# A change to a kernel

A Trainium2 kernel in raw Bass. Each change is traced through the code before it is run; then its result is given, and at the end why.

## The inputs

From the reference program:

~~~python
kernel_name = 'mk_audio_tower_d1_tok_audfeat256_r4_011a84'
~~~

The reference program's inputs, by name, type and shape:

~~~text
x: float32 [8, 375, 64]
L0_tok_l_in_w: float32 [192, 64]
L0_tok_l_in_b: float32 [192]
L0_tok_l_out_w: float32 [64, 64]
L0_tok_l_out_b: float32 [64]
L0_tok_ln1_g: float32 [64]
L0_tok_ln1_b: float32 [64]
L0_tok_ff_w1: float32 [256, 64]
L0_tok_ff_b1: float32 [256]
L0_tok_ff_w2: float32 [64, 256]
L0_tok_ff_b2: float32 [64]
L0_tok_ln2_g: float32 [64]
L0_tok_ln2_b: float32 [64]
L0_tok_m_in_w: float32 [192, 64]
L0_tok_m_in_b: float32 [192]
L0_tok_m_out_w: float32 [64, 64]
L0_tok_m_out_b: float32 [64]
L0_attn_W_Q: float32 [64, 64]
L0_attn_W_K: float32 [64, 64]
L0_attn_W_V: float32 [64, 64]
L0_ffn_Wq_pk: float32 [64, 512]
L0_ffn_pk_keys: float32 [2, 64, 8, 32]
L0_ffn_Wq: float32 [64, 512]
L0_ffn_keys_table: float32 [32768, 64]
L0_ffn_values_table: float32 [32768, 64]
L0_ffn_Wo: float32 [512, 64]
~~~

## The kernel

This version passes the check below. Parts that the changes do not touch are left out, as marked.

~~~python
from contextlib import ExitStack
import concourse.bass as bass
from concourse import mybir
import numpy as np
ALU = mybir.AluOpType
ACT = mybir.ActivationFunctionType
AX = mybir.AxisListType
F32 = mybir.dt.float32
F32R = mybir.dt.float32r
F16 = mybir.dt.float16
BF16 = mybir.dt.bfloat16
B, L, D = 8, 375, 64
NPAIR = B // 2
KSIZE = 32
LOUT = L - KSIZE + 1
NF = L // 2 + 1
S = NF + 1
# ... lines 18 to 23 left out
TT = ((0, 128), (128, 128), (256, 88))
NT = len(TT)
DFF = 4 * D
NKEY = 64
TOPK = 16
DKEY = 32
NCH = NKEY * NKEY // 128
NCAND = 100
NEG = -3.0e38
FAR = -30000.0
DELTA = 5e-7
CONST = {}
# ... lines 36 to 72 left out
def token_mixer(nc, ps, hT, const, weight, bias, epst, cst, wts, bia, consts, xrows, xcols, weights, biases):
    with ExitStack() as ctx:
        def sb(name, shape, dt=F32):
            return ctx.enter_context(nc.sbuf_tensor(name, shape, dt))
        def sem(name):
            return ctx.enter_context(nc.semaphore(name))
# ... lines 79 to 92 left out
        Z = sb("Z", [95, 4, 4])
# ... lines 94 to 113 left out
        s_const, s_dft, s_sel, s_x, s_xT, s_w = sem("s_const"), sem("s_dft"), sem("s_sel"), sem("s_x"), sem("s_xT"), sem("s_w")
        dft_done, sq_done, power_done, amp_done = sem("dft_done"), sem("sq_done"), sem("power_done"), sem("amp_done")
        last_done, src_done = sem("last_done"), sem("src_done")
        qk_mm, v_mm, q_ready, k_ready, v_ready = sem("qk_mm"), sem("v_mm"), sem("q_ready"), sem("k_ready"), sem("v_ready")
        qz_ready, score_done, max_done, ebias_done = sem("qz_ready"), sem("score_done"), sem("max_done"), sem("ebias_done")
        exp_done, ptr_done, pt0_ready, pt1_ready = sem("exp_done"), sem("ptr_done"), sem("pt0_ready"), sem("pt1_ready")
        rz_ready, pn_ready, pv_done, oT_ready = sem("rz_ready"), sem("pn_ready"), sem("pv_done"), sem("oT_ready")
        proj_mm, res_done = sem("proj_mm"), sem("res_done")
        mean_mm, cen_done, sqr_done, var_mm, rstd_done, norm_done, ln_done = (
            sem("mean_mm"), sem("cen_done"), sem("sqr_done"), sem("var_mm"), sem("rstd_done"), sem("norm_done"), sem("ln_done"))
        ff1_mm, relu_done, ff2_mm = sem("ff1_mm"), sem("relu_done"), sem("ff2_mm")
        kv2_mm, q2_mm, kv2_ready, q2_ready, q2z_ready = sem("kv2_mm"), sem("q2_mm"), sem("kv2_ready"), sem("q2_ready"), sem("q2z_ready")
        s2_mm, soft2, p2_mm, p2T_ready, o2_mm, om_done, o2_ready, tau_mm = (
            sem("s2_mm"), sem("soft2"), sem("p2_mm"), sem("p2T_ready"), sem("o2_mm"), sem("om_done"), sem("o2_ready"), sem("tau_mm"))
        plus_done, tau_step, win_step, tsum_step, mix_done = sem("plus_done"), sem("tau_step"), sem("win_step"), sem("tsum_step"), sem("mix_done")
        zero_done, vz_zeroed, kp_ready, vz_ready, log_done = sem("zero_done"), sem("vz_zeroed"), sem("kp_ready"), sem("vz_ready"), sem("log_done")
# ... lines 130 to 133 left out
        with nc.Block() as block:
# ... lines 135 to 148 left out
            def _(pool):
# ... lines 150 to 168 left out
                with pool.Fori(0, NPAIR // 2) as pp:
                    for par in range(2):
                        p = pp * 2 + par
                        following = (p + 1) % NPAIR
                        for t in range(8):
                            n = QT[t // 4][1]
                            pool.wait_ge(rz_ready, 8 * p + t + 1)
                            nc.gpsimd.tensor_tensor(P[0:n, t % 4, :, :], P[0:n, t % 4, :, :],
                                                    rz[0:n, t % 4, :, None].to_broadcast([n, 4, S]), ALU.mult).then_inc(pn_ready, 1)
# ... lines 178 to 319 left out
            def _(act):
# ... lines 321 to 341 left out
                def exponentials(t):
                    hf, n = t % 2, QT[t // 4][1]
                    for j in range(4):
                        a = nc.scalar.activation(P[0:n, t % 4, j, :], ps[0:n, 2 * hf + j // 2, (j % 2) * S:(j % 2 + 1) * S],
                                                 ACT.Exp, bias=ebias[0:n, hf, j:j + 1], scale=DH ** -0.5,
                                                 accum_out=Z[0:n, t % 4, j:j + 1])
# ... lines 348 to 351 left out
                with act.Fori(0, NPAIR) as p:
                    def copy_turned(t):
                        act.wait_ge(ptr_done, 8 * p + t + 1)
                        nc.scalar.activation(PT[:, t % 2, 1, :], ps[0:95, 5, 0:380], ACT.Copy).then_inc(pt1_ready, 1)
# ... lines 356 to 385 left out
                nc.scalar.activation(s2[:, :], ps[:, 7, 0:S], ACT.Exp, bias=m2[:, 1:2], scale=DH ** -0.5,
                                     accum_out=z2[:, 0:1]).then_inc(soft2, 1)
# ... lines 388 to 392 left out
            def _(dve):
                V = nc.vector
                def layer_norm(k, gain, shift):
                    for g in range(2):
                        dve.wait_ge(mean_mm, 2 * k + g + 1)
                        V.tensor_tensor(cen[:, two[g], :], x1[:, two[g], :], bank2(g), ALU.subtract).then_inc(cen_done, 1)
                    for g in range(2):
                        dve.wait_ge(rstd_done, 2 * k + g + 1)
                        V.scalar_tensor_tensor(sqr[:, two[g], :], cen[:, two[g], :], gain, rstd[:, two[g], :], ALU.mult, ALU.mult).then_inc(norm_done, 1)
                        dve.wait_ge(norm_done, 2 * k + g + 1)
                        V.tensor_scalar(x1[:, two[g], :], sqr[:, two[g], :], shift, None, ALU.add).then_inc(ln_done, 1)
# ... lines 404 to 406 left out
                for p in range(NPAIR):
                    dve.wait_ge(sq_done, p + 1)
                    V.tensor_tensor(amp[:, p, :], sq[:, p, 0:NF], sq[:, p, NF:2 * NF], ALU.add).then_inc(power_done, 1)
# ... lines 410 to 412 left out
                V.tensor_tensor(src[:, :, :], src[:, :, :], const("pe")[:, None, :].to_broadcast([128, NPAIR, S]), ALU.add).then_inc(src_done, 1)
                dve.wait_ge(s_w, 32)
                for g in range(2):
                    dve.wait_ge(qk_mm, 3 + g)
                    V.tensor_scalar(kT[:, two[g], :], bank2(6 + g), bias("bk1"), None, ALU.add).then_inc(k_ready, 1)
                def row_max(k, t):
                    hf, n = t % 2, QT[t // 4][1]
                    dve.wait_ge(score_done, k + 1)
                    V.tensor_reduce(negmax[0:n, hf, :].rearrange("p (b h) -> p b h", b=2),
                                    ps[0:n, 2 * hf:2 * hf + 2, 0:2 * S].rearrange("p b (h k) -> p b h k", h=2),
                                    AX.X, ALU.max, negate=True).then_inc(max_done, 1)
                    dve.wait_ge(max_done, k + 1)
                    V.tensor_scalar(ebias[0:n, hf, :], negmax[0:n, hf, :], DH ** -0.5, None, ALU.mult).then_inc(ebias_done, 1)
                def mask_queries(par, p, b2):
                    q = qT[:, p:p + 1, :] if isinstance(p, int) else qT[:, bass.ds(p, 1), :]
                    V.tensor_tensor(qz[:, par, b2, :, :], q.to_broadcast([128, H, S]),
                                    const("batch_head")[:, H * b2:H * b2 + H, None].to_broadcast([128, H, S]), ALU.mult).then_inc(qz_ready, 1)
# ... lines 430 to 433 left out
                row_max(1, 1)
                with dve.Fori(0, NPAIR // 2) as pp:
                    for par in range(2):
                        p = pp * 2 + par
                        def copy_turned(t):
                            dve.wait_ge(ptr_done, 8 * p + t + 1)
                            V.tensor_copy(PT[:, t % 2, 0, :], ps[0:95, 4, 0:380]).then_inc(pt0_ready, 1)
                        for t in range(8):
# ... lines 442 to 444 left out
                            row_max(8 * p + (t + 2), (t + 2) % 8)
                            if t >= 1:
                                copy_turned(t - 1)
                            if t in (1, 3):
                                mask_queries(1 - par, (p + 1) % NPAIR, t // 2)
                        copy_turned(7)
                for g in range(2):
                    dve.wait_ge(proj_mm, g + 1)
                    V.scalar_tensor_tensor(x1[:, two[g], :], bank2(4 + g), bias("bo1"), src[:, two[g], :], ALU.add, ALU.add).then_inc(res_done, 1)
                layer_norm(0, bias("g1"), bias("b1"))
                for g in range(2):
                    dve.wait_ge(ff2_mm, 2 * g + 2)
                    V.scalar_tensor_tensor(x1[:, two[g], :], bank2(4 + g), bias("fb2"), x1[:, two[g], :], ALU.add, ALU.add).then_inc(res_done, 1)
                layer_norm(1, bias("g2"), bias("b2"))
                dve.wait_ge(q2_mm, 1)
                V.tensor_scalar(q2[:, :], ps[:, 6, 0:NPAIR], bias("bq2"), None, ALU.add).then_inc(q2_ready, 1)
                dve.wait_ge(q2_ready, 1)
                dve.wait_ge(zero_done, 3)
                V.tensor_tensor(q2z[:, :, 0:2 * H], q2[:, :, None].to_broadcast([128, NPAIR, 2 * H]),
                                const("batch_head")[:, None, :].to_broadcast([128, NPAIR, 2 * H]), ALU.mult).then_inc(q2z_ready, 1)
                dve.wait_ge(s2_mm, 1)
                V.tensor_reduce(m2[:, 0:1], ps[:, 7, 0:S], AX.X, ALU.max, negate=True).then_inc(soft2, 1)
                dve.wait_ge(soft2, 1)
                V.tensor_scalar(m2[:, 1:2], m2[:, 0:1], DH ** -0.5, None, ALU.mult).then_inc(soft2, 1)
# ... lines 469 to 471 left out
                V.tensor_scalar(s2[:, :], s2[:, :], z2[:, 1:2], None, ALU.mult).then_inc(soft2, 1)
# ... lines 473 to 476 left out
                V.tensor_tensor(om[:, :, :], ps[:, 5, 0:2 * H * NPAIR].rearrange("p (a h) -> p a h", a=NPAIR),
                                const("batch_head")[:, None, :].to_broadcast([128, NPAIR, 2 * H]), ALU.mult).then_inc(om_done, 1)
                dve.wait_ge(om_done, 1)
                V.tensor_reduce(o2[:, :], om[:, :, :], AX.X, ALU.add).then_inc(o2_ready, 1)
                dve.wait_ge(o2_ready, 1)
                V.tensor_scalar(o2[:, :], o2[:, :], bias("bv2"), None, ALU.add).then_inc(o2_ready, 1)
                dve.wait_ge(tau_mm, 1)
                V.tensor_scalar(sp[:, 0, :], ps[:, 2, 0:NPAIR], bias("bo2"), None, ALU.add).then_inc(plus_done, 1)
# ... lines 485 to 487 left out
                V.scalar_tensor_tensor(sp[:, 2, :], sp[:, 1, :], 2.0, sp[:, 0, :], ALU.mult, ALU.subtract).then_inc(plus_done, 1)
                dve.wait_ge(plus_done, 5)
                V.tensor_tensor(sp[:, 5, :], sp[:, 4, :], sp[:, 1, :], ALU.add).then_inc(plus_done, 1)
                dve.wait_ge(plus_done, 6)
                V.tensor_scalar(sp[:, 6, :], sp[:, 5, :], 0.1, 0.01, ALU.mult, ALU.max).then_inc(plus_done, 1)
                dve.wait_ge(plus_done, 7)
                V.tensor_scalar(tau[:, 0, :], sp[:, 6, :], 1.0, None, ALU.min).then_inc(tau_step, 1)
                for k in range(5):
                    n = 1 << k
                    dve.wait_ge(tau_step, k + 1)
                    if k < 4:
                        V.tensor_tensor(tau[:, k + 1, :], tau[:, k, :], tau[:, k, :], ALU.mult).then_inc(tau_step, 1)
                    if k == 0:
                        V.tensor_scalar(tsum[:, 0, :], tau[:, 0, :], 1.0, None, ALU.add).then_inc(tsum_step, 1)
                    else:
                        dve.wait_ge(tsum_step, k)
                        V.scalar_tensor_tensor(tsum[:, k, :], tau[:, k, :], 1.0, tsum[:, k - 1, :], ALU.add, ALU.mult).then_inc(tsum_step, 1)
# ... lines 505 to 508 left out
                    for p in range(NPAIR):
                        V.scalar_tensor_tensor(win[:, k % 2, p, 0:width], frm[:, p, 0:width], tau[:, k, p:p + 1],
                                               frm[:, p, n:n + width], ALU.mult, ALU.add).then_inc(win_step, 1)
# ... lines 512 to 515 left out
                for p in range(NPAIR):
                    V.tensor_scalar(hT[:, p, :], win[:, 0, p, 0:LOUT], tsum[:, 5, p:p + 1], None, ALU.mult).then_inc(mix_done, 1)
def retention(nc, ps, hT, x2T, epst, const, weight):
    with ExitStack() as ctx:
        def sb(name, shape, dt=F32):
            return ctx.enter_context(nc.sbuf_tensor(name, shape, dt))
        def sem(name):
            return ctx.enter_context(nc.semaphore(name))
# ... lines 524 to 529 left out
        rv = sb("r_v", [128, NT, NPAIR * 128])
        dec = sb("r_dec", [128, 2, NT, LOUT])
        mean_mm, cen_done, sqr_done, var_mm, log_done, rlog_done, ln_done = (
            sem("r_mean_mm"), sem("r_cen"), sem("r_sqr"), sem("r_var_mm"), sem("r_log"), sem("r_rstd"), sem("r_ln"))
        raw_mm, raw_ready, rot_mm, cos_done, sin_done, rot_ready = (
            sem("r_raw_mm"), sem("r_raw_ready"), sem("r_rot_mm"), sem("r_cos"), sem("r_sin"), sem("r_rot"))
        v_mm, v_ready, score_mm, dec_ready, ret_mm, ret_done = (
            sem("r_v_mm"), sem("r_v_ready"), sem("r_score_mm"), sem("r_dec"), sem("r_ret_mm"), sem("r_ret"))
        def flat(a):
            return a.rearrange("p a s -> p (a s)")
        with nc.Block() as block:
            @block.tensor
            def _(pe):
# ... lines 543 to 569 left out
                def scores(b):
                    p, rows = b // 2, slice(64 * (b % 2), 64 * (b % 2) + 64)
                    pe.wait_ge(rot_ready, NPAIR + p + 1)
                    if b == 0:
                        pe.wait_ge(v_ready, NT)
                        pe.wait_ge(sin_done, 2 * NPAIR)
                    if b >= 2:
                        pe.wait_ge(dec_ready, NT * (b - 1))
# ... lines 578 to 580 left out
                def mix(b):
                    p, b2 = b // 2, b % 2
                    pe.wait_ge(dec_ready, NT * (b + 1))
                    if b >= 2:
                        pe.wait_ge(ret_done, b - 1)
                    for t, (t0, n) in enumerate(TT):
                        mm = nc.tensor.matmul(ps[64 * b2:64 * b2 + 64, 6 + b2, t0:LOUT],
                                              rv[0:n, t, 128 * p + 64 * b2:128 * p + 64 * b2 + 64],
                                              dec[0:n, b2, t, 0:LOUT - t0], start=(t == 0), stop=(t == NT - 1))
# ... lines 590 to 618 left out
            def _(pool):
                for w in range(2):
                    for p in range(NPAIR):
# ... lines 622 to 624 left out
                        nc.gpsimd.tensor_tensor(rcos[:, p, :], raw[:, w, p, :], const("cos"), ALU.mult).then_inc(cos_done, 1)
            @block.vector
            def _(dve):
                V = nc.vector
                def layer_norm(k):
                    for p in range(NPAIR):
                        dve.wait_ge(mean_mm, NPAIR * k + p + 1)
                        V.tensor_tensor(cen[:, p, :], hT[:, p, :], ps[:, p, 0:LOUT], ALU.subtract).then_inc(cen_done, 1)
                    for p in range(NPAIR):
                        dve.wait_ge(rlog_done, NPAIR * k + p + 1)
                        V.tensor_tensor(x2T[:, p, :], cen[:, p, :], rstd[:, p, :], ALU.mult).then_inc(ln_done, 1)
                layer_norm(0)
                for w in range(2):
                    for p in range(NPAIR):
                        dve.wait_ge(rot_mm, NPAIR * w + p + 1)
                        dve.wait_ge(cos_done, NPAIR * w + p + 1)
                        V.tensor_tensor(raw[:, w, p, :], ps[:, 4 * w + p, 0:LOUT], const("sin"), ALU.mult).then_inc(sin_done, 1)
                        dve.wait_ge(sin_done, NPAIR * w + p + 1)
                        V.tensor_tensor(rqk[:, w, p, :], raw[:, w, p, :], rcos[:, p, :], ALU.add).then_inc(rot_ready, 1)
                def decay(b):
                    for t, (t0, n) in enumerate(TT):
                        dve.wait_ge(score_mm, NT * b + t + 1)
                        if b >= 2:
                            dve.wait_ge(ret_mm, b - 1)
                        V.tensor_tensor(dec[0:n, b % 2, t, 0:LOUT - t0], ps[0:n, 3 * (b % 2) + t, 0:LOUT - t0],
                                        const("decay")[0:n, 0:LOUT - t0], ALU.mult).then_inc(dec_ready, 1)
                def add(b):
                    rows = slice(64 * (b % 2), 64 * (b % 2) + 64)
                    dve.wait_ge(ret_mm, b + 1)
                    V.tensor_tensor(hT[rows, b // 2, :], hT[rows, b // 2, :], ps[rows, 6 + b % 2, 0:LOUT], ALU.add).then_inc(ret_done, 1)
                for b in range(B):
                    decay(b)
                    if b >= 1:
                        add(b - 1)
                add(B - 1)
                layer_norm(1)
def product_key_attention(nc, ps, hT, x2T, const, pkw, wq, wo, tables, out):
    with ExitStack() as ctx:
        def sb(name, shape, dt=F32):
            return ctx.enter_context(nc.sbuf_tensor("k_" + name, shape, dt))
        def sem(name):
# ... lines 666 to 672 stand in the diff
        NPART = 2 * NSPLIT // 8
        FIRST_ROW = (2, 6)
        RING, SPLIT_RING = 8, 4
        LEAD = 5
        MID0, MID1 = 6, 7
# ... lines 678 to 689 left out
        y = sb("y", [128, B, NT, D])
        xs = sb("xs", [64, LOUT])
        xq = sb("xq", [64, 2, LOUT])
        sS = sb("sS", [128, NT, 2, NKEY])
        rp = sb("rp", [128, NT, 2, NKEY])
        top = sb("top", [128, NT, 2, TOPK])
        cand = sb("cand", [128, NT, NCAND])
# ... lines 697 to 703 stand in the diff
        gain = sb("gain", [128, 2, NT])
        aS = sb("aS", [128, NT, 5, 32])
        spl = sb("spl", [128, NT, 5, 2, 32], F16)
        X = sb("X", [128, 2, 4, LOUT], F16)
        W = sb("W", [128, RING, 2, LOUT])
# ... lines 709 to 712 left out
        vw = sb("vw", [128, NT, D])
        qT = sb("qT", [128, 2, LOUT])
        P = sb("P", [128, NT, LOUT])
        nmax = sb("nmax", [128, NT])
        zz = sb("zz", [128, NT])
        rz = sb("rz", [128, NT])
        PT = sb("PT", [128, NT, LOUT])
        s_tab, tab_high_ready, tab_low_ready = [sem("s_tab0"), sem("s_tab1")], sem("tab_high_ready"), sem("tab_low_ready")
        high_done, low_done = sem("high_done"), sem("low_done")
        s_load, s_wo, s_out, passed = sem("s_load"), sem("s_wo"), sem("s_out"), sem("passed")
# ... lines 723 to 731 stand in the diff
        gains_mm, gains_ready, kv_ready, vw_mm, vw_ready, q_mm, qT_ready = (
            sem("gains_mm"), sem("gains_ready"), sem("kv_ready"), sem("vw_mm"), sem("vw_ready"), sem("q_mm"), sem("qT_ready"))
        s_mm, nmax_done, p_done, rz_ready, pn_ready, pt_mm, pt_ready, pt1_ready = (
            sem("s_mm"), sem("nmax_done"), sem("p_done"), sem("prz_ready"), sem("pn_ready"), sem("ppt_mm"),
            sem("ppt_ready"), sem("pt1_ready"))
        y_mm, y_done = sem("y_mm"), sem("y_done")
        AHEAD = {q_mm: 1, gain_ready: 1, main_done: 8, y_done: 1}
        def ahead(s):
            return AHEAD[s]
        def wait_alone(eng, s, value):
            eng.wait_ge(s, value)
            eng.sem_inc(passed, 1)
# ... lines 744 to 748 left out
        def part_of(t, slot, pair, half):
            if isinstance(pair, int):
                at = (2 * pair + half) * NPART
                return t[:, slot, at:at + NPART, :]
            return t[:, slot, bass.ds(pair * (2 * NPART) + half * NPART, NPART), :]
        def rows_of(slot, pair, half):
            first = FIRST_ROW[half]
            if isinstance(pair, int):
                return tab[:, slot, 8 * pair + first:8 * pair + first + NPART, :]
            return tab[:, slot, bass.ds(pair * 8 + first, NPART), :]
        def score_area(t, pj):
            return ((4 + pj, 0), (4 + pj, 128), (MID1, 0))[t]
        def rounds(eng, body):
            with eng.Fori(0, H // 2) as hh:
                for slot in range(2):
                    body.head(hh, slot)
                    with eng.Fori(0, NPAIR) as pair:
                        for par in range(2):
                            g = hh * 8 + pair + 4 * slot
                            i = hh * 16 + pair * 2 + (8 * slot + par)
                            body.item(i, slot, par, g, pair)
        with nc.Block() as block:
            @block.sync
            def _(sync):
# ... lines 773 to 788 left out
                for n in range(1, 3):
                    wait_alone(sync, sim_mm, n)
                    sync.dma_start(xs[:, :], x2T[64 * (n % 2):64 * (n % 2) + 64, n // 2, :]).then_inc(xs_ready, 16)
                class Body:
# ... lines 793 to 798 left out
                    def item(i, slot, par, g, pair):
# ... lines 800 to 802 left out
                        sync.dma_start(xq[:, par, :], tokens(par, pair + 1)).then_inc(xq_ready, 16)
                        wait_alone(sync, sim_mm, i + 3)
                        sync.dma_start(xs[:, :], tokens(1 - par, pair + (1 + par))).then_inc(xs_ready, 16)
                rounds(sync, Body)
                sync.wait_ge(xq_ready, 16 * (H * B + 2))
                sync.wait_ge(xs_ready, 16 * (H * B + 2))
            @block.tensor
            def _(pe):
                mm_, tr_ = nc.tensor.matmul, nc.tensor.transpose
                eye = const("eye")
                def similarities(n, par, head):
                    if isinstance(n, int) and n == 0:
                        pe.wait_ge(tok_ready, 1)
                    else:
                        if not isinstance(n, int):
                            pe.wait_ge(x_ready, n * 2 - 2)
                        wait_alone(pe, xs_ready, n * 16)
# ... lines 820 to 822 left out
                    mm.then_inc(sim_mm, 1)
                def turn_scores(n, r):
                    if r == 0:
                        pe.wait_ge(low_step, n + 1)
                        pe.wait_ge(sim_ready, n + 2)
# ... lines 828 to 835 left out
                def log_weights(i, par, d):
                    for k in range(2):
                        c = 2 * d + k
                        mm = mm_(ps[:, 2 * (d % 2) + k, 0:LOUT], sel[:, (c // 8) % 2, c % 8, :], X[:, par, c // 8, :], start=True, stop=True)
# ... lines 840 to 861 left out
                def spread_gains(i, pj):
                    pe.wait_ge(y_done, i + ahead(y_done))
                    pe.wait_ge(gain_ready, i + ahead(gain_ready))
                    for t, (t0, m) in enumerate(TT):
                        mm = tr_(ps[:, MID1, t0:t0 + m], gain[0:m, pj, t:t + 1].to_broadcast([m, 128]), eye[0:m, 0:m])
# ... lines 867 to 895 left out
                def attention_output(i):
                    pe.wait_ge(pt_ready, i + 1)
                    pe.wait_ge(pt1_ready, i + 1)
                    for t, (t0, m) in enumerate(TT):
                        for kt, (k0, kn) in enumerate(TT[:t + 1]):
                            mm = mm_(ps[0:m, MID1, 64 * t:64 * t + 64], PT[0:kn, kt, t0 - k0:t0 - k0 + m], vw[0:kn, kt, :],
                                     start=(kt == 0), stop=(kt == t))
                    mm.then_inc(y_mm, 1)
# ... lines 904 to 921 left out
                pe.wait_ge(y_ready0, NT)
# ... lines 923 to 931 left out
                class Body:
# ... lines 933 to 937 left out
                    def item(i, slot, par, g, pair):
                        nj = 1 - par
                        for d in range(NDC):
# ... lines 941 to 945 left out
                            else:
                                if d + LEAD == NDC:
                                    pe.wait_ge(x_ready, i * 2 + 3)
                                log_weights(i + 1, nj, d + LEAD - NDC)
                            table_sum(i, slot, par, d)
                            if d == 1:
                                spread_gains(i, nj)
                            if d == 5:
                                queries(i, slot, par, nj)
                                project_values(i, g // 4 if par else ((g + 31) // 4) % 8)
                            if d == 6:
                                similarities(i + 2, par, (g + 1) // 4)
                            if d == 7:
# ... lines 959 to 970 stand in the diff
                project_values(n, H - 1)
                attention_scores(n, 1, last=True)
                turn_probabilities(n, 1)
                attention_output(n)
            @block.scalar
            def _(act):
                A = nc.scalar.activation
                def copy_similarities(n):
                    act.wait_ge(sim_mm, n + 1)
                    if not isinstance(n, int) or n > 0:
                        act.wait_ge(a_ready, n * 2)
                    A(sS[:, 0:2, :, :], ps[:, MID0, 0:256], ACT.Copy)
                    A(sS[0:88, 2, :, :], ps[0:88, MID0, 256:384], ACT.Copy).then_inc(sim_ready, 1)
# ... lines 984 to 990 stand in the diff
                    A(spl[:, :, :, 0, :], aS[:, :, :, :], ACT.Copy).then_inc(high_ready, 1)
                def copy_turned(n, par, r):
                    act.wait_ge(x_mm, n * 2 + (r + 1))
                    A(X[:, par, 2 * r:2 * r + 2, :], ps[:, MID0, :].bitcast(F16)[:, 0:2 * LOUT], ACT.Copy).then_inc(x_ready, 1)
                def exponentials(i, d):
# ... lines 996 to 1002 left out
                def table_high(slot, loads, pair, half):
                    act.wait_ge(s_tab[slot], loads * 32)
                    o, rows = part_of(tab_high, slot, pair, half), rows_of(slot, pair, half)
                    A(o, rows, ACT.Copy).then_inc(tab_high_ready, 1)
# ... lines 1007 to 1016 left out
                def probabilities(i, pj, t):
                    act.wait_ge(nmax_done, i * 3 + 3)
                    m, (bank, c0) = TT[t][1], score_area(t, pj)
                    A(P[0:m, t, 0:TT[t][0] + m], ps[0:m, bank, c0:c0 + TT[t][0] + m], ACT.Exp, bias=nmax[0:m, t:t + 1],
                      accum_out=zz[0:m, t:t + 1]).then_inc(p_done, 1)
                def copy_turned_probabilities(i):
                    act.wait_ge(pt_mm, i + 1)
                    A(PT[:, 0, :], ps[:, MID1, 0:LOUT], ACT.Copy)
                    A(PT[0:88, 2, 0:88], ps[0:88, MID1, LOUT:LOUT + 88], ACT.Copy).then_inc(pt_ready, 1)
# ... lines 1026 to 1036 left out
                high_part(0)
                for pair in range(NPAIR):
                    for half in range(2):
                        table_high(0, 1, pair, half)
                copy_similarities(1)
                copy_turned(0, 0, 0)
                copy_turned(0, 0, 1)
# ... lines 1044 to 1047 left out
                        weights_high(0, d)
                class Body:
                    @staticmethod
                    def head(hh, slot):
                        pass
                    @staticmethod
# ... lines 1054 to 1063 stand in the diff
                                exponentials(i + 1, d + LEAD - NDC)
                            if (d + LEAD - 2) % NDC in SPLITS:
                                if d + LEAD - 2 < NDC:
                                    weights_high(i, d + LEAD - 2)
                                else:
# ... lines 1069 to 1092 stand in the diff
                copy_projected_values(n)
                for t in range(NT):
                    probabilities(n, 1, t)
                copy_turned_probabilities(n)
                act.wait_ge(y_done, n + 1 + ahead(y_done))
                for t, (t0, m) in enumerate(TT):
                    act.dma_start(out[:, t0:t0 + m, :].rearrange("b t d -> t b d"), y[0:m, :, t, :]).then_inc(s_out, 16)
                act.wait_ge(s_out, 16 * NT)
            @block.gpsimd
            def _(pool):
                G = nc.gpsimd
# ... lines 1104 to 1119 stand in the diff
                                    spl[:, :, :, 0, :], ALU.subtract).then_inc(low_step, 1)
                def weights_low(i, d):
                    q = split_at(d)
                    pool.wait_ge(high_done, i * NSPLIT + (q + 1))
                    G.tensor_tensor(W_low[:, q % SPLIT_RING, :, :], W[:, d % RING, :, :], W_high[:, q % SPLIT_RING, :, :].bitcast(F32),
                                    ALU.subtract).then_inc(low_done, 1)
                def table_low(slot, head, pair, half):
                    pool.wait_ge(tab_high_ready, head * 8 + (pair * 2 + (half + 1)))
# ... lines 1128 to 1137 stand in the diff
                class Body:
                    @staticmethod
                    def head(hh, slot):
                        pass
                    @staticmethod
                    def item(i, slot, par, g, pair):
                        for d in range(NDC):
                            if d == 1:
                                centre_second(i + 1)
# ... lines 1147 to 1152 stand in the diff
                                    weights_low(i, d + LEAD - 2)
                                else:
# ... lines 1155 to 1162 stand in the diff
                V = nc.vector
                def halves_max(n, second):
                    if second:
                        wait_alone(dve, top_step, n * STEPS + 12)
                    else:
                        wait_alone(dve, sim_ready, n + 1)
                    for t, (t0, m) in enumerate(TT):
                        for p in range(2):
                            o = top[0:m, t, p, 8:16] if second else top[0:m, t, p, 0:8]
                            V.max(o, (rp if second else sS)[0:m, t, p, :]).then_inc(top_step, 1)
                def halves_drop(n, p):
# ... lines 1174 to 1221 stand in the diff
                                           ALU.is_ge, ALU.mult).then_inc(w_done, 1)
                def scale_sums(i, pj):
                    dve.wait_ge(gains_ready, i + 1)
                    dve.wait_ge(main_done, i * NDC + ahead(main_done))
                    V.tensor_tensor(kv[:, :], ps[:, 4 + pj, 0:LOUT], gains[:, :], ALU.mult).then_inc(kv_ready, 1)
                def row_max(i, pj):
                    dve.wait_ge(s_mm, i + 1)
                    for t, (t0, m) in enumerate(TT):
                        bank, c0 = score_area(t, pj)
                        V.tensor_reduce(nmax[0:m, t:t + 1], ps[0:m, bank, c0:c0 + t0 + m], AX.X, ALU.max, negate=True).then_inc(nmax_done, 1)
                def row_sum(i):
                    dve.wait_ge(p_done, i * 3 + 3)
                    V.reciprocal(rz[:, :], zz[:, :]).then_inc(rz_ready, 1)
                def copy_turned_probabilities(i, pj):
                    dve.wait_ge(pt_mm, i + 1)
                    V.tensor_copy(PT[:, 1, 0:216], ps[:, 4 + pj, 0:216]).then_inc(pt1_ready, 1)
                def add_output(i, b):
                    dve.wait_ge(y_mm, i + 1)
                    for t, (t0, m) in enumerate(TT):
                        o = y[0:m, b, t, :] if isinstance(b, int) else y[0:m, bass.ds(b, 1), t, :].rearrange("p a d -> p (a d)")
                        a = V.scalar_tensor_tensor(o, ps[0:m, MID1, 64 * t:64 * t + 64], rz[0:m, t:t + 1], o, ALU.mult, ALU.add)
# ... lines 1243 to 1250 left out
                V.memset(top[:, 2, :, :], 0.0).then_inc(zeroed, 1)
                V.memset(gain[:, :, :], 0.0).then_inc(zeroed, 1)
                V.memset(zz[:, :], 1.0).then_inc(zeroed, 1)
                cast(sel[:, :, :, :].rearrange("p w c m -> p (w c m)"), "sel")
                cast(eye16[:, :], "eye")
# ... lines 1256 to 1276 stand in the diff
                for pair in range(NPAIR):
                    for half in range(2):
                        V.tensor_tensor(part_of(tab_low, 0, pair, half), rows_of(0, pair, half),
                                        part_of(tab_high, 0, pair, half).bitcast(F32), ALU.subtract).then_inc(tab_low_ready, 1)
                halves(1)
                class Body:
                    @staticmethod
                    def head(hh, slot):
                        pass
                    @staticmethod
# ... lines 1287 to 1292 stand in the diff
                                weights(i + 1, d + LEAD - 1 - NDC)
# ... lines 1294 to 1299 stand in the diff
                            if d == 3:
                                threshold(i + 1)
                            if d == 4:
                                scale_sums(i, nj)
# ... lines 1304 to 1329 stand in the diff
                scale_sums(n, 1)
                row_max(n, 1)
                row_sum(n)
                copy_turned_probabilities(n, 1)
                add_output(n, B - 1)
def _constants():
    c = np.zeros((128, NCONST), np.float32)
    def put(name, a):
        lo, hi = CONST[name]
        a = np.asarray(a, np.float64 if a.dtype == np.float64 else np.float32)
        c[:a.shape[0], lo:hi] = a.reshape(a.shape[0], -1)
# ... lines 1341 to 1424 left out
~~~

## The check

Each version is built for the chip and then run in the instruction-level simulator with its race detector on. The run must end, and the outputs must be finite and agree with the reference within bounds. A version can fail by a data race, a semaphore race, a deadlock, NaN or inf, wrong values, a read of memory that it has not written, or a refusal by the build. The simulator fills memory that was never written with NaN and refuses most reads of bytes that still belong to an earlier tile. The race detector takes semaphore waits and drains, with what follows from them, as order. Queue order serves between TensorE's matmuls and transposes, except in the row-tile case below; on another engine it does not order a compute instruction's write after an earlier compute instruction's read, whatever the distance. It also counts as data races, when nothing orders them, two engines on one PSUM bank and 32-partition quadrant, reads included; two matmuls from different row tiles of one tiling mode into one bank and quadrant; and two Pool instructions in which different Q7 cores both read or both write the same 16 partitions, the cores being counted from each operand's start partition. A wait on an engine's compute instruction covers its earlier compute instructions. Most reads of SBUF or PSUM bytes last written under another tensor's name are refused, padding included.

## Change 1, to the kernel above

~~~diff
--- before.py
+++ after.py
@@ -666,7 +666,7 @@
             return ctx.enter_context(nc.semaphore("k_" + name))
         NDC = NCH // 2
         WINDOW = (0, 2, 3, 1)
-        STEPS = 6 + 6 + 6 + 2 + 1 + 3 + 3 + 3
+        STEPS = 6 + 6 + 6 + 2 + 3 + 1 + 3 + 3
         SPLIT = (1, 3)
         SPLITS = [d for d in range(NDC) if d % 4 in SPLIT]
         NSPLIT = len(SPLITS)
@@ -697,7 +697,7 @@
         rc = sb("rc", [128, NT, NCAND])
         fin = sb("fin", [128, NT, TOPK])
         small = sb("small", [128, 5, NT])
-        MX, AM, LOW, DT, EDT = range(5)
+        MX, AM, FLOOR, DT, EDT = range(5)
         off = sb("off", [128, NT])
         ecs = sb("ecs", [128, NT, NCAND])
         zs = sb("zs", [128, NT])
@@ -723,9 +723,9 @@
         cast_done, zeroed, wf_mm, wf_ready, y_mm0, y_ready0 = (
             sem("cast_done"), sem("zeroed"), sem("wf_mm"), sem("wf_ready"), sem("y_mm0"), sem("y_ready0"))
         tok_ready, xq_ready = sem("tok_ready"), sem("xq_ready")
-        xs_ready, sim_mm, sim_ready, top_step, thr_step, rel_ready, ecs_ready, z_done, rz_z, gain_ready = (
-            sem("xs_ready"), sem("sim_mm"), sem("sim_ready"), sem("top_step"), sem("thr_step"), sem("rel_ready"), sem("ecs_ready"),
-            sem("z_done"), sem("rz_z"), sem("gain_ready"))
+        xs_ready, sim_mm, sim_ready, top_step, cand_step, mx_ready, thr_step, rel_ready, ecs_ready, z_step, z_done, rz_z, gain_ready = (
+            sem("xs_ready"), sem("sim_mm"), sem("sim_ready"), sem("top_step"), sem("cand_step"), sem("mx_ready"), sem("thr_step"), sem("rel_ready"),
+            sem("ecs_ready"), sem("z_step"), sem("z_done"), sem("rz_z"), sem("gain_ready"))
         a_ready, clamped, low_step, high_ready, x_mm, x_ready = (
             sem("a_ready"), sem("clamped"), sem("low_step"), sem("high_ready"), sem("x_mm"), sem("x_ready"))
         log_mm, e_done, w_done, main_done = sem("log_mm"), sem("e_done"), sem("w_done"), sem("main_done")
@@ -959,12 +959,11 @@
                                 attention_scores(i, nj)
                             if d == 9:
                                 turn_scores(i + 1, 0)
-                            if d == 12:
+                            if d == 11:
                                 turn_probabilities(i, nj)
                             if d == 13:
+                                attention_output(i)
                                 turn_scores(i + 1, 1)
-                            if d == 14:
-                                attention_output(i)
                 rounds(pe, Body)
                 n = H * B
                 spread_gains(n, 1)
@@ -984,7 +983,7 @@
                 def candidate_weights(n):
                     act.wait_ge(rel_ready, n + 1)
                     A(ecs[:, :, :], ecs[:, :, :], ACT.Exp)
-                    act.wait_ge(thr_step, n * 4 + 3)
+                    act.wait_ge(thr_step, n * 2 + 2)
                     A(small[:, EDT, :], small[:, DT, :], ACT.Exp).then_inc(ecs_ready, 1)
                 def high_part(n):
                     act.wait_ge(clamped, n * 2 + 2)
@@ -1054,10 +1053,6 @@
                     def item(i, slot, par, g, pair):
                         nj = 1 - par
                         for d in range(NDC):
-                            if d == 6:
-                                high_part(i + 1)
-                            if d == 10:
-                                copy_turned(i + 1, nj, 0)
                             if d + LEAD < NDC:
                                 exponentials(i, d + LEAD)
                             else:
@@ -1069,24 +1064,26 @@
                                     weights_high(i + 1, d + LEAD - 2 - NDC)
                             if d == 2:
                                 copy_gains(i)
-                            if d == 4:
+                            if d == 5:
                                 candidate_weights(i + 1)
                             if d == 6:
+                                high_part(i + 1)
                                 copy_queries(i, par, nj)
                                 copy_projected_values(i)
                             if d == 7:
                                 copy_similarities(i + 2)
+                            if d == 9:
+                                probabilities(i, nj, 0)
+                                probabilities(i, nj, 1)
                             if d == 10:
-                                probabilities(i, nj, 0)
-                            if d == 11:
-                                probabilities(i, nj, 1)
                                 probabilities(i, nj, 2)
+                                copy_turned(i + 1, nj, 0)
+                            if d == 12:
+                                copy_turned_probabilities(i)
                             if d == 13:
-                                copy_turned_probabilities(i)
+                                table_high(1 - slot, i // 16 + (1 + slot), pair, par)
                             if d == 14:
                                 copy_turned(i + 1, nj, 1)
-                            if d == 15:
-                                table_high(1 - slot, i // 16 + (1 + slot), pair, par)
                 rounds(act, Body)
                 n = H * B
                 copy_gains(n)
@@ -1104,16 +1101,34 @@
                 def centre(n, a, o):
                     G.tensor_tensor(aS[:, :, a:4:2, :], sS[:, :, a, :].rearrange("p t (u j) -> p t u j", u=2),
                                     o.to_broadcast([128, NT, 2, 32]), ALU.subtract).then_inc(a_ready, 1)
+                def candidates(n):
+                    pool.wait_ge(top_step, n * STEPS + 18)
+                    pool.wait_ge(z_done, n)
+                    for c, lo, hi, k in ((0, 0, 4, 16), (64, 4, 16, 3)):
+                        G.tensor_tensor(cand[:, :, c:c + (hi - lo) * k].rearrange("p t (a b) -> p t a b", b=k),
+                                        top[:, :, 1, lo:hi, None].to_broadcast([128, NT, hi - lo, k]),
+                                        top[:, :, 0, None, 0:k].to_broadcast([128, NT, hi - lo, k]), ALU.add).then_inc(cand_step, 1)
                 def centre_second(n):
-                    pool.wait_ge(top_step, n * STEPS + 24)
+                    pool.wait_ge(top_step, n * STEPS + 18)
                     pool.wait_ge(high_ready, n)
                     centre(n, 1, top[:, :, 1, 0, None, None])
                 def relative_sums(n):
-                    pool.wait_ge(top_step, n * STEPS + 24)
+                    pool.wait_ge(top_step, n * STEPS + 22)
                     G.tensor_tensor(ecs[:, :, :], cand[:, :, :], fin[:, :, 0:1].to_broadcast([128, NT, NCAND]), ALU.subtract).then_inc(rel_ready, 1)
+                def offsets(n):
+                    pool.wait_ge(mx_ready, n + 1)
+                    G.tensor_tensor(off[:, :], small[:, MX, :], top[:, :, 1, 0], ALU.subtract).then_inc(thr_step, 1)
+                    G.tensor_tensor(small[:, DT, :], small[:, MX, :], fin[:, :, 0], ALU.subtract).then_inc(thr_step, 1)
                 def centre_first(n):
-                    pool.wait_ge(thr_step, n * 4 + 4)
+                    pool.wait_ge(thr_step, n * 2 + 1)
                     centre(n, 0, off[:, :, None, None])
+                def chosen_weights(n):
+                    pool.wait_ge(z_step, n * 2 + 1)
+                    pool.wait_ge(ecs_ready, n + 1)
+                    G.tensor_tensor(ecs[:, :, :], ecs[:, :, :], rc[:, :, :], ALU.mult).then_inc(z_step, 1)
+                def token_gain(n, par):
+                    pool.wait_ge(rz_z, n + 1)
+                    G.tensor_tensor(gain[:, par, :], small[:, EDT, :], zs[:, :], ALU.mult).then_inc(gain_ready, 1)
                 def low_part(n):
                     pool.wait_ge(high_ready, n + 1)
                     G.tensor_tensor(spl[:, :, :, 1, :], aS[:, :, :, :],
@@ -1128,10 +1143,15 @@
                     G.tensor_tensor(part_of(tab_low, slot, pair, half), rows_of(slot, pair, half),
                                     part_of(tab_high, slot, pair, half).bitcast(F32), ALU.subtract).then_inc(tab_low_ready, 1)
                 pool.wait_ge(zeroed, 6)
-                centre_second(0)
+                candidates(0)
+                centre(0, 1, top[:, :, 1, 0, None, None])
                 relative_sums(0)
+                offsets(0)
                 centre_first(0)
                 low_part(0)
+                chosen_weights(0)
+                token_gain(0, 0)
+                candidates(1)
                 for d in range(LEAD - 2):
                     if d in SPLITS:
                         weights_low(0, d)
@@ -1147,6 +1167,7 @@
                             if d == 2:
                                 relative_sums(i + 1)
                             if d == 4:
+                                offsets(i + 1)
                                 centre_first(i + 1)
                             if (d + LEAD - 2) % NDC in SPLITS:
                                 if d + LEAD - 2 < NDC:
@@ -1155,8 +1176,14 @@
                                     weights_low(i + 1, d + LEAD - 2 - NDC)
                             if d == 6:
                                 low_part(i + 1)
-                            if d == 15:
+                            if d == 8:
+                                chosen_weights(i + 1)
+                            if d == 11:
+                                token_gain(i + 1, 1 - par)
+                            if d == 13:
                                 table_low(1 - slot, i // 8 + 1, pair, par)
+                            if d == 14:
+                                candidates(i + 2)
                 rounds(pool, Body)
             @block.vector
             def _(dve):
@@ -1174,48 +1201,40 @@
                     wait_alone(dve, top_step, n * STEPS + 6)
                     for t, (t0, m) in enumerate(TT):
                         V.match_replace(rp[0:m, t, p, :], top[0:m, t, p, 0:8], sS[0:m, t, p, :], NEG).then_inc(top_step, 1)
-                def candidates(n):
+                def largest_score(n):
                     dve.wait_ge(top_step, n * STEPS + 18)
-                    for r, c, lo, hi, k in ((0, 0, 0, 4, 16), (1, 64, 4, 16, 3)):
-                        V.tensor_tensor(cand[:, :, c:c + (hi - lo) * k].rearrange("p t (a b) -> p t a b", b=k),
-                                        top[:, :, 1, lo:hi, None].to_broadcast([128, NT, hi - lo, k]),
-                                        top[:, :, 0, None, 0:k].to_broadcast([128, NT, hi - lo, k]), ALU.add).then_inc(top_step, 1)
-                def largest_score(n):
                     V.tensor_reduce(small[:, AM, :], top[:, :, :, :].rearrange("p t a k -> p t (a k)"), AX.X, ALU.max,
                                     apply_absolute_value=True).then_inc(top_step, 1)
                 def sums_max(n, second):
-                    wait_alone(dve, top_step, n * STEPS + (27 if second else 21))
+                    if second:
+                        wait_alone(dve, top_step, n * STEPS + 26)
+                    else:
+                        wait_alone(dve, cand_step, n * 2 + 2)
                     for t in range(NT):
                         o = fin[:, t, 8:16] if second else fin[:, t, 0:8]
                         V.max(o, (rc if second else cand)[:, t, :]).then_inc(top_step, 1)
                 def sums_drop(n):
-                    wait_alone(dve, top_step, n * STEPS + 24)
+                    wait_alone(dve, top_step, n * STEPS + 22)
                     for t in range(NT):
                         V.match_replace(rc[:, t, :], fin[:, t, 0:8], cand[:, t, :], NEG).then_inc(top_step, 1)
+                def floors(n):
+                    V.tensor_scalar(small[:, FLOOR, :], fin[:, :, 0], -80.0, None, ALU.add).then_inc(top_step, 1)
                 def threshold(n):
                     dve.wait_ge(top_step, n * STEPS + STEPS)
-                    mx = fin[:, :, 0]
-                    V.scalar_tensor_tensor(small[:, LOW, :], small[:, AM, :], -DELTA, fin[:, :, 15], ALU.mult, ALU.add).then_inc(thr_step, 1)
-                    dve.wait_ge(thr_step, n * 4 + 1)
-                    V.scalar_tensor_tensor(small[:, MX, :], mx, -80.0, small[:, LOW, :], ALU.add, ALU.max).then_inc(thr_step, 1)
-                    dve.wait_ge(thr_step, n * 4 + 2)
-                    V.tensor_tensor(small[:, DT, :], small[:, MX, :], mx, ALU.subtract).then_inc(thr_step, 1)
-                    V.tensor_tensor(off[:, :], small[:, MX, :], top[:, :, 1, 0], ALU.subtract).then_inc(thr_step, 1)
+                    for t in range(NT):
+                        o = V.tensor_scalar(small[:, MX, t:t + 1], fin[:, t, 15:16], small[:, AM, t:t + 1], small[:, FLOOR, t:t + 1],
+                                            ALU.add, ALU.max)
+                    o.then_inc(mx_ready, 1)
                 def clamp_scores(n):
                     dve.wait_ge(a_ready, n * 2 + 2)
                     V.tensor_scalar(aS[:, :, 4, :], aS[:, :, 0, :], -NEG, FAR, ALU.min, ALU.max).then_inc(clamped, 1)
                     dve.wait_ge(clamped, n * 2 + 1)
                     V.tensor_scalar(aS[:, :, 0:4, :], aS[:, :, 0:4, :], -NEG, FAR, ALU.min, ALU.max).then_inc(clamped, 1)
                 def softmax_sum(n):
-                    dve.wait_ge(ecs_ready, n + 1)
-                    for t in range(NT):
-                        V.scalar_tensor_tensor(ecs[:, t, :], cand[:, t, :], small[:, MX, t:t + 1], ecs[:, t, :], ALU.is_ge, ALU.mult,
-                                               accum_out=zs[:, t:t + 1]).then_inc(z_done, 1)
-                def token_gain(n, par):
-                    dve.wait_ge(z_done, n * 3 + 3)
+                    dve.wait_ge(z_step, n * 2 + 2)
+                    V.tensor_reduce(zs[:, :], ecs[:, :, :], AX.X, ALU.add).then_inc(z_done, 1)
+                    dve.wait_ge(z_done, n + 1)
                     V.reciprocal(zs[:, :], zs[:, :]).then_inc(rz_z, 1)
-                    dve.wait_ge(rz_z, n + 1)
-                    V.tensor_tensor(gain[:, par, :], small[:, EDT, :], zs[:, :], ALU.mult).then_inc(gain_ready, 1)
                 def weights(i, d):
                     dve.wait_ge(e_done, i * NDC + (d + 1))
                     V.scalar_tensor_tensor(W[:, d % RING, :, :], ps[:, 2 * (d % 2):2 * (d % 2) + 2, 0:LOUT], 0.0, W[:, d % RING, :, :],
@@ -1256,21 +1275,26 @@
                 cast(eyeb[:, :], "eye")
                 cast(causb[:, :], "causal")
                 dve.wait_ge(zeroed, 6)
+                def chosen(n):
+                    dve.wait_ge(mx_ready, n + 1)
+                    for t in range(NT):
+                        o = V.tensor_scalar(rc[:, t, :], cand[:, t, :], small[:, MX, t:t + 1], None, ALU.is_ge)
+                    o.then_inc(z_step, 1)
                 def halves(n):
                     halves_max(n, False)
                     halves_drop(n, 0)
                     halves_drop(n, 1)
                     halves_max(n, True)
-                    candidates(n)
                     largest_score(n)
                 halves(0)
                 sums_max(0, False)
+                floors(0)
                 sums_drop(0)
                 sums_max(0, True)
                 threshold(0)
+                chosen(0)
                 clamp_scores(0)
                 softmax_sum(0)
-                token_gain(0, 0)
                 for d in range(LEAD - 1):
                     weights(0, d)
                 dve.wait_ge(tab_high_ready, 8)
@@ -1287,6 +1311,8 @@
                     def item(i, slot, par, g, pair):
                         nj = 1 - par
                         for d in range(NDC):
+                            if d == 9:
+                                row_max(i, nj)
                             if d + LEAD - 1 < NDC:
                                 weights(i, d + LEAD - 1)
                             else:
@@ -1294,6 +1320,7 @@
                             if d == 0:
                                 sums_max(i + 1, False)
                             if d == 1:
+                                floors(i + 1)
                                 sums_drop(i + 1)
                             if d == 2:
                                 sums_max(i + 1, True)
@@ -1304,26 +1331,21 @@
                             if d == 5:
                                 clamp_scores(i + 1)
                             if d == 6:
-                                softmax_sum(i + 1)
-                            if d == 7:
-                                token_gain(i + 1, nj)
+                                chosen(i + 1)
                             if d == 8:
                                 halves_max(i + 2, False)
-                            if d == 9:
-                                row_max(i, nj)
                             if d == 10:
                                 halves_drop(i + 2, 0)
+                                softmax_sum(i + 1)
                             if d == 11:
                                 halves_drop(i + 2, 1)
+                                row_sum(i)
                             if d == 12:
+                                copy_turned_probabilities(i, nj)
+                            if d == 13:
                                 halves_max(i + 2, True)
-                            if d == 13:
-                                row_sum(i)
-                                copy_turned_probabilities(i, nj)
                             if d == 14:
-                                candidates(i + 2)
                                 largest_score(i + 2)
-                            if d == 15:
                                 add_output(i, pair * 2 if par else ((pair + 3) % 4) * 2 + 1)
                 rounds(dve, Body)
                 n = H * B
~~~

### Trace

1. The hunks, in order.
- `STEPS` is reordered and its sum is unchanged.
- `LOW` becomes `FLOOR` in `small`.
- New semaphores are `cand_step`, `mx_ready` and `z_step`.
- PE: `turn_probabilities` moves to d=11 and `attention_output` to d=13.
- ACT: the `thr_step` wait is renumbered. `candidate_weights`, `high_part`, `copy_turned`, `probabilities`, `copy_turned_probabilities` and `table_high` move.
- Pool: gains `candidates`, `offsets`, `chosen_weights` and `token_gain`, with waits renumbered to 18 and 22.
- DVE helpers: `largest_score`, `sums_max`, `sums_drop`, `floors`, `threshold` and `softmax_sum` change. `candidates` and `token_gain` leave.
- DVE prologue: adds `floors(0)` and `chosen(0)`.
- DVE loop: rearranged.

2. `STEPS`. Old sum: 6+6+6+2+1+3+3+3 = 30. New sum: 6+6+6+2+3+1+3+3 = 30. Do the new increments of `top_step` per n add up to 30?
- `halves_max` first: 3 tiles × 2 = 6.
- `halves_drop` p=0 and p=1: 3 + 3, giving 12. This matches the wait `n * STEPS + 12`.
- `halves_max` second: 6, giving 18.
- `largest_score`: one `tensor_reduce`, giving 19.
- `sums_max` first: 3, giving 22. This matches the wait 22 in `sums_drop`.
- `floors`: 1, giving 23.
- `sums_drop`: 3, giving 26. This matches the wait 26.
- `sums_max` second: 3, giving 29.

The total is 29. The two old increments from `candidates` now go to `cand_step`, and the new term 2 has only one increment behind it.

3. Where does 29 against 30 bite? `threshold(0)` has `dve.wait_ge(top_step, n * STEPS + STEPS)`, which is a wait for 30. All printed increments of `top_step` come from DVE. Those for n=0 stand ahead of this wait in its queue, and those for n=1 stand behind it. The left-out lines 1243-1250 served a passing count of 30 with the old terms, so they add nothing. DVE therefore stops at `threshold(0)` with 29, if the run gets that far.

4. What runs on DVE before that wait? The prologue order is `halves(0)`, `sums_max(0, False)`, `floors(0)`, `sums_drop(0)`, `sums_max(0, True)`, `threshold(0)`. `sums_max(0, False)` waits for `cand_step` 2. Pool's `candidates(0)` waits for `top_step` 18 and `z_done` 0, both met, and posts 2. The ranges written are columns 0..63 and 64..99, which fill all 100 columns of `cand`. Pool reads `top`, an SBUF tensor whose tile-2 padding is memset before `zeroed` 6. That part moves on.

5. `floors(0)`: `V.tensor_scalar(small[:, FLOOR, :], fin[:, :, 0], -80.0, None, ALU.add).then_inc(top_step, 1)`. Who writes `fin[:, :, 0]`, and what orders the read? The writers are the three `V.max(o, ...)` with `o = fin[:, t, 0:8]` for t=0,1,2, posting 20, 21 and 22. `floors` opens with no wait, and no instruction stands between the t=2 max and `floors(0)`. The only wait for 22 is in `sums_drop`, which comes after it. The `cand_step` wait precedes the writes, so it cannot cover them.

6. Could DVE's queue order close this? The Trainium skill's VectorE page says the DRAIN between two vector instructions does not make a same-engine read-after-write safe. It gives stale reads measured with no semaphore between consecutive ops. The check takes waits and drains as order and, among compute instructions, grants queue order only between TensorE's matmuls and transposes, the row-tile case apart. The surrounding code agrees: `row_max` waits for `max_done` before reading `negmax`, and `sums_drop` waits for 22 before reading the same `fin`. The read of `fin[:, 2, 0]` directly behind its writer is therefore unordered.

7. The loop copy: `sums_max(i + 1, False)` at d=0 and `floors(i + 1)` at d=1 have one `weights` between them. That waits for `e_done`, which ACT posts from other data, so no wait on `top_step` 22 stands there either. The run does not get past the prologue.

8. Other DVE values. `threshold` uses `ALU.add` of `fin[:, t, 15:16]` with `small[:, AM, t]`. The old code multiplied `AM` by `-DELTA`, and now no printed line scales `AM`. With a 16th sum s and a largest absolute half score a, the threshold becomes s + a instead of s − 5e-7·a. That would drop chosen candidates, and possibly all of them, leaving a zero sum for `reciprocal`. This is a later fault, behind the wait of step 3.

9. Pool additions. `offsets` posts `thr_step` twice per n. `centre_first` waits for 2n+1, which covers `off`, and ACT waits for 2n+2, which covers `DT`. `chosen_weights` waits for `z_step` 2n+1 from DVE's `chosen` and for `ecs_ready`, then posts 2n+2. `softmax_sum` waits for 2n+2, then reduces, waits for `z_done` n+1 and takes the reciprocal. `token_gain` waits for `rz_z`. All operands are in SBUF, which Pool may touch. `candidates(n)` waits for `z_done` n, so the previous comparisons reading `cand` are behind it. These counts close.

10. PE and ACT moves. `attention_output` still waits for `pt_ready` and `pt1_ready`, both posted by code placed at d=12. ACT's `probabilities` at d=9 waits for `nmax_done`, which `row_max`, now at the head of d=9 on DVE, supplies. Bank MID1 sharing rests partly on left-out lines. All of this comes after the prologue.

11. Weighing. Two faults are met in the DVE prologue on every schedule. The unordered read of `fin` in `floors(0)` comes earlier in the queue. The wait for 30 with only 29 posted comes three calls later. The unscaled `AM` lies behind both. With the race detector on, the forecast is a report of `floors` reading `fin` against the preceding `V.max`. The stop at `threshold(0)` is the alternative, should that pair not be reported before the run halts.

Verdict before the run: it fails with a data race (chance of passing: 2 in 100).

### Result

The version failed with a data race.

~~~text
RaceCondition: Single-core race (core 0)
READ(k_fin) without proper synchronization with prior op WRITE(k_fin) which is DVE instruction #315, but this READ is only synchronized with DVE instructions through #313.
Prior Instruction I-4725 : DVE Max out=[dt.float32@k_fin_set:[[48, 128], [1, 8]]] in=[dt.float32@k_cand_set:[[300, 128], [1, 100]]]  update:S[k_top_step]++1
Current Instruction I-4728 : DVE TensorScalarPtr out=[dt.float32@k_small_set+6:[[15, 128], [1, 3]]] in=[dt.float32@k_fin_set:[[48, 128], [16, 3]], -80] op0=AluOpType.add reverse0=False op1=AluOpType.bypass reverse1=False apply_transpose=False is_tensor_scalar_addr=False is_scalar_tensor_tensor=False is_tensor_tensor_scan=False negate_second_output=False  update:S[k_top_step]++1
~~~

## Trying a fix

Steps 5 and 6 found it: READ(k_fin), I-4728, is `floors(0)`, and WRITE(k_fin), I-4725, is DVE #315, covered only through #313. The helper needs `top_step` 22. Steps 2 and 8's missing post and `-DELTA` factor are mended there too.

~~~diff
--- before.py
+++ after.py
@@ -1208,5 +1208,5 @@
                 def sums_max(n, second):
                     if second:
-                        wait_alone(dve, top_step, n * STEPS + 26)
+                        wait_alone(dve, top_step, n * STEPS + 27)
                     else:
                         wait_alone(dve, cand_step, n * 2 + 2)
@@ -1219,4 +1219,6 @@
                         V.match_replace(rc[:, t, :], fin[:, t, 0:8], cand[:, t, :], NEG).then_inc(top_step, 1)
                 def floors(n):
+                    dve.wait_ge(top_step, n * STEPS + 22)
+                    V.tensor_scalar(small[:, AM, :], small[:, AM, :], -DELTA, None, ALU.mult).then_inc(top_step, 1)
                     V.tensor_scalar(small[:, FLOOR, :], fin[:, :, 0], -80.0, None, ALU.add).then_inc(top_step, 1)
                 def threshold(n):
~~~

The wait for 22 covers all three `V.max` writes and `largest_score`, so both operations in `floors` read finished data. They post 23 and 24, the drops reach 27 and the second maxima 30, which equals `STEPS`. `AM` again carries `-DELTA` when `threshold` adds it. Pool's wait for 22 stays right, since the later posts follow the counted ones. The remaining risk is a hazard in the moved PE, ACT or Pool calls, partly behind left-out lines. Chance of passing: 77 in 100.

The patched version passed the check.

The pass confirms that the read of `fin` is now ordered and that the count closes: 6+3+3+6+1+3+2+3+3 = 30. The patch cures the fault and keeps every move of the change; the patched version was not run on a chip. The wait for 22 that stays in `sums_drop` is now met before it is reached. The wait and the `-DELTA` multiply were not tested apart. The terms of `STEPS` still stand in another order than the posts, though the sum is right.

## Why change 1 failed

The deciding rule comes from the check: among compute instructions, queue order serves only between TensorE's matmuls and transposes, except in the row-tile case, so a DVE read after a DVE write needs a wait or drain. Before the change, `threshold` read `fin[:, :, 0]` only behind its wait for the full `n * STEPS + STEPS`, which covered the `V.max` writes.

The count has a rule of its own: a wait for at least 30 passes only if 30 posts can come before it, and every post for that n stands ahead of it in the same queue.

On a chip, the VectorE page reports stale same-engine reads without a semaphore, and says one intervening DVE op removed the measured cases. Here the t=2 max directly precedes the read, so a stale value is possible; this particular pair was not measured. Independently, the wait for 30 with 29 increments would hang a chip by the code (not run).

The trace in hindsight. The forecast was right. Step 5 decided it, with step 6 supplying the rule; the writer that the message names has no offset into `fin`, so it is the t=0 `Max`, where step 6 singled out the t=2 one, which the same missing wait leaves unordered. Step 5's "The only wait for 22 is in `sums_drop`" holds for DVE's queue alone: Pool's `relative_sums` also waits for 22, which orders nothing for `floors`. Step 3 rested on left-out lines for other `top_step` increments; the patched version, which adds exactly one increment for each n and passes, supports the count of steps 2 and 3, though the hang itself was not run. Step 8's unscaled `AM` follows from the printed lines; the patched version multiplies by `-DELTA` again, and the effect of leaving it out was not run. Step 10's doubt about MID1 is settled only as far as the patched version's pass in the check.

To carry over. When a change inserts a VectorE instruction into a semaphore-counted chain, check that waits or drains, with what follows from them, order it after the writers of what it reads and after the earlier readers and writers of what it writes, and recount the chain's increments against its constant.
